# A change to a kernel

A Trainium2 kernel in raw Bass. Each change is traced through the code before it is run; then its result is given, and at the end why.

## The inputs

From the reference program:

~~~python
kernel_name = 'mk_prb_d2_jaxref_r8_62ca04'
~~~

The reference program's inputs, by name, type and shape:

~~~text
L0_attn_x: float32 [4, 256, 256]
L0_attn_Wq: float32 [256, 2048]
L0_attn_bq: float32 [2048]
L0_attn_Wk: float32 [256, 2048]
L0_attn_bk: float32 [2048]
L0_attn_Wv: float32 [256, 2048]
L0_attn_bv: float32 [2048]
L0_attn_Wo: float32 [2048, 256]
L0_attn_bo: float32 [256]
L0_ffn_W: float32 [256, 256]
L0_ffn_bias: float32 [256]
L0_ffn_rw1: float32 [64, 256]
L0_ffn_rb1: float32 [64]
L0_ffn_rw2: float32 [32, 64]
L0_ffn_rb2: float32 [32]
L0_ffn_A: float32 [16, 16, 256]
L0_ffn_B: float32 [16, 256, 16]
L0_ffn_gates: float32 [16]
L1_attn_weight_qkv: float32 [384, 256]
L1_attn_weight_proj: float32 [256, 256]
L1_ffn_Wr: float32 [256, 32]
L1_ffn_Wg: float32 [32, 256, 176]
L1_ffn_Wu: float32 [32, 256, 176]
L1_ffn_Wd: float32 [32, 176, 256]
L1_ffn_Wsg: float32 [256, 704]
L1_ffn_Wsu: float32 [256, 704]
L1_ffn_Wsd: float32 [704, 256]
L1_ffn_Wse: float32 [256, 1]
~~~

## The kernel

This version passes the check below. Parts that the changes do not touch are left out, as marked.

~~~python
from contextlib import ExitStack
import concourse.bass as bass
from concourse import mybir
F32 = mybir.dt.float32
FR = mybir.dt.float32r
BF16 = mybir.dt.bfloat16
U32 = mybir.dt.uint32
ALU = mybir.AluOpType
ACT = mybir.ActivationFunctionType
AX = mybir.AxisListType.X
P = 128
B, T, D = 4, 256, 256
N = B * T
NT = N // P
C = D // P
# ... lines 16 to 24 left out
EXPERT_STEPS += [("turn", 7), ("shared", (8, 0)), ("down", 7), ("shared", (8, 1))]
EXPERT_STEPS += [("shared", (q, k)) for q in (9, 10, 11) for k in range(2)]
PROJ_AFTER = 6
TOPK_FIRST = 6
AHEAD = 11
E0, RANK, HID = 16, 16, 64
H1, D1, G1 = 16, 16, 4
SCALE1 = float(D1) ** -0.5
# ... lines 33 to 38 stand in the diff
SLOTS = E1 * CAP
GR = SLOTS // P
EPG = E1 // GR
EPS = 1e-5
MASKED = -1.0e30
def program(nc, a, out):
    ctx = ExitStack()
    with ctx:
        def sb(name, shape, dt=F32):
            return ctx.enter_context(nc.sbuf_tensor(name, shape, dt))
        def sem(name):
            return ctx.enter_context(nc.semaphore(name))
        pb = [ctx.enter_context(nc.psum_tensor(f"bank{i}", [P, 512], F32)) for i in range(8)]
        ident = sb("ident", [P, P])
        identb = sb("identb", [P, P], BF16)
        maskb = sb("maskb", [P, P], BF16)
        trib = sb("trib", [P, P], BF16)
# ... lines 56 to 61 stand in the diff
        stats = sb("stats", [P, NT, 6])
        mv = sb("mv", [P, NT, 2])
        rstd = sb("rstd", [P, NT])
        at_wa = nc.sbuf_base
        WA = sb("WA", [P, 2, 2, 1024], FR)
        WAF = nc.alloc_sbuf_tensor_at("WAF", [P, 4096], F32, offset=at_wa)
        at0 = nc.sbuf_base
        arena = sb("arena", [P, 35840])
        def region(at, words):
            return arena[:, at:at + words]
        QO = region(0, 16384).rearrange("p (h b t) -> p h b t", h=H, b=B)
        QOb = region(0, 16384).rearrange("p (h b t k) -> p h b t k", h=H, b=B, k=16)
        WQ = region(16384, 4096)
        WQv = WQ.rearrange("p (g c n) -> p g c n", g=4, c=C)
        WOv = WQ.rearrange("p (h n) -> p h n", h=H)
        KVR = region(31744, 1024).rearrange("p (a c n) -> p a c n", a=2, c=C)
        KTf = region(20480, 4096)
# ... lines 79 to 81 left out
        Vf = region(24576, 4096)
# ... lines 83 to 88 left out
        stP = Vf[:, 2304:2816].rearrange("p (o i) -> p o i", o=2)
        stR1 = Vf[0:HID, 2816:3072]
        stR2 = Vf[0:E0, 3072:3136]
        VB = Vf[0:48, 3136:3264]
        bo2 = Vf[:, 3264:3776].rearrange("p (o i) -> p o i", o=2)
        Pb = region(28672, 768).rearrange("p (i n) -> p i n", i=2)
        PTb = region(29440, 768).rearrange("p (i n) -> p i n", i=2)
# ... lines 96 to 105 stand in the diff
        bqs = sb("bqs", [P, H])
        rg = sb("rg", [P, 2, E0])
        HT = region(32768, N)
        lg = sb("lg", [P, NT, E0])
        top = sb("top", [P, NT, 8])
        topi = sb("topi", [P, NT, 8], U32)
        topf = sb("topf", [P, NT, 8])
# ... lines 113 to 115 left out
        WXT = region(33792, 2048).rearrange("p (c n) -> p c n", c=C)
        at1 = nc.sbuf_base
        FRX = sb("FRX", [P, 4096], FR)
        FRF = nc.alloc_sbuf_tensor_at("FRF", [P, 4096], F32, offset=at1)
        WOP = [w.rearrange("p (s h n) -> p s h n", s=2, h=H // 2)
               for w in (FRX[:], WA[:].rearrange("p a s n -> p (a s n)"))]
        OS = nc.alloc_sbuf_tensor_at("OS", [P, 4, 2, H // 2, P], FR, offset=at0 + 4 * 20480)
        up_parts = [(region(0, 2816),), (region(4864, 2816),), (XT[:].rearrange("p c n -> p (c n)")[:, 0:1408], FRF[:, 1536:2944]),
                    (region(24576, 2816),)]
        WGU = [[w.rearrange("p (e c n) -> p e c n", e=EPG // len(ws_), c=C) for w in ws_] for ws_ in up_parts]
        WD = [w.rearrange("p (e c n) -> p e c n", e=EPG, c=2)
              for w in (region(2816, 2048), region(7680, 2048), region(33792, 2048), WAF[:, 2048:4096])]
# ... lines 128 to 131 left out
        SGR = region(9728, 3072).rearrange("p (a c n) -> p a c n", a=2, c=C)
        ACTT = [region(12800 + N * m, N) for m in range(3)] + [WAF[:, 0:N], WAF[:, N:2 * N], region(27648, N)]
        G = region(0, 8192).rearrange("p (j k n) -> p j k n", j=NT, k=K1)
        HTE = region(15872, 512).rearrange("p (i k n) -> p i k n", i=2, k=2)
        QS = region(16384, 3360).rearrange("p (j n) -> p j n", j=NT)
        HE = region(19744, 352).rearrange("p (i n) -> p i n", i=2)
        PR = [region(27648, 1024).rearrange("p (i n) -> p i n", i=4),
              FRF[:, 2944:3968].rearrange("p (i n) -> p i n", i=4)]
        SD = FRF[:, 0:1536].rearrange("p (m n) -> p m n", m=FC)
        AOT = XT
        XE = region(28672, 2048).rearrange("p (c n) -> p c n", c=C)
        SC = region(30720, 512).rearrange("p (f i h j) -> p f i h j", f=2, i=4, h=H1)
        SCf = region(30720, 512).rearrange("p (x j) -> p x j", j=4)
        XN2 = region(31744, 2048).rearrange("p (j n) -> p j n", j=NT)
        AO = XN2
        YE = region(22528, 2048).rearrange("p (g n) -> p g n", g=GR)
# ... lines 148 to 151 left out
        selb = sb("selb", [P, NT, E1], BF16)
        sel = sb("sel", [P, NT, E1])
        tmp1 = sb("tmp1", [P, NT, E1])
        posm = sb("posm", [P, NT, E1])
# ... lines 156 to 162 left out
        rows = nc.dram_tensor("expert_rows", (SLOTS, D), F32, kind="Internal").ap()
# ... lines 164 to 170 left out
        s_wq = [sem(f"wq_loaded{g}") for g in range(4)]
        s_sw = sem("small_weights_loaded")
        s_bo = sem("output_biases_loaded")
        s_kv = sem("kv_weights_loaded")
        s_wo = sem("wo_loaded")
        s_pool = sem("pool_step_done")
        s_const = sem("constants_ready")
        s_pad = sem("padding_ready")
        s_st = sem("ln_stats_done")
        s_var = sem("var_ready")
        s_std = sem("std_ready")
# ... lines 182 to 192 stand in the diff
        s_qf = sem("q_filled")
        s_qa = sem("q_copied_by_act")
        s_qd = sem("q_copied_by_dve")
        s_ht = sem("router_hidden_done")
        s_hs = sem("router_silu_done")
        s_lg = sem("router_logits_done")
        s_lc = sem("router_logits_copied")
# ... lines 200 to 221 left out
        s_sg = sem("shared_up_weights_loaded")
        s_sd = sem("shared_down_weights_loaded")
        s_ew = [sem(f"expert_up_weights_loaded{i}") for i in range(4)]
        s_ed = [sem(f"expert_down_weights_loaded{i}") for i in range(4)]
        s_va2 = sem("var2_ready")
        s_sd2 = sem("std2_ready")
        s_xn2 = sem("xn2_ready")
# ... lines 229 to 235 stand in the diff
        s_qc = sem("qkv_copied")
        s_gh = sem("shared_weight_high_ready")
        s_gl = sem("shared_weight_low_ready")
        s_sf = sem("shared_filled")
        s_ss = sem("shared_silu_done")
        s_sm = sem("shared_product_done")
        s_d1 = sem("gate_logit_differences_ready")
# ... lines 243 to 295 left out
        def _(sp):
            for b in range(B):
                sp.dma_start(X[:, 2 * b:2 * b + 2, :], x_t[:, b]).then_inc(s_x[b], 16)
                if b == 1:
                    sp.dma_start(WQv[:, 0], wq_t[:, :, 0:512]).then_inc(s_wq[0], 16)
            for i, n in enumerate(("bq", "bk", "bv")):
# ... lines 302 to 304 left out
            sp.wait_ge(s_pad, 3)
            sp.dma_start(rb1c[0:HID, :], a["L0_ffn_rb1"].rearrange("(p a) -> p a", a=1)).then_inc(s_r, 16)
            sp.dma_start(rg[:, 0], a["L0_ffn_rb2"][0:E0].partition_broadcast(P)).then_inc(s_r, 16)
            sp.dma_start(rg[:, 1], a["L0_ffn_gates"].partition_broadcast(P)).then_inc(s_r, 16)
            sp.dma_start(WQv[:, 1], wq_t[:, :, 512:1024]).then_inc(s_wq[1], 16)
            sp.dma_start(stW, two(a["L0_ffn_W"])).then_inc(s_sw, 16)
            sp.dma_start(stA, a["L0_ffn_A"].rearrange("(o e) r i -> (e r) o i", o=2)).then_inc(s_sw, 16)
            for o in range(2):
                sp.dma_start(stB[:, o], a["L0_ffn_B"][:, P * o:P * o + P, :].rearrange("e p r -> p e r")).then_inc(s_sw, 16)
            sp.dma_start(stQKV, two(a["L1_attn_weight_qkv"])).then_inc(s_sw, 16)
            sp.dma_start(stP, two(a["L1_attn_weight_proj"])).then_inc(s_sw, 16)
            sp.dma_start(bo2[:, 0], a["L0_attn_bo"].partition_broadcast(P)).then_inc(s_bo, 16)
            sp.dma_start(bo2[:, 1], a["L0_ffn_bias"].partition_broadcast(P)).then_inc(s_bo, 16)
# ... lines 318 to 325 stand in the diff
            load_kv(0)
            sp.wait_ge(s_wl, 4)
            sp.dma_start(WOv, a["L0_attn_Wo"].rearrange("(h d) n -> d h n", d=P)).then_inc(s_wo, 16)
            for p in range(1, PAIRS):
                sp.wait_ge(s_wl, 4 + p)
                load_kv(p)
            sp.wait_ge(s_pd, 1)
            for i, n in enumerate(("Wsg", "Wsu")):
# ... lines 334 to 338 left out
            for g in range(GR):
                e, i = slice(EPG * g, EPG * g + EPG), g % PLACES
                if g == 2:
                    sp.wait_ge(s_l2, NT)
                    sp.wait_ge(s_qk, NT)
# ... lines 344 to 346 left out
                for k, n in enumerate(("Wg", "Wu")):
                    w = a["L1_ffn_" + n][e].rearrange("e (c p) n -> p e c n", p=P)
                    m = EPG // len(WGU[i])
                    for h, part in enumerate(WGU[i]):
                        sp.dma_start(part[:, :, :, F1 * k:F1 * k + F1], w[:, m * h:m * h + m]).then_inc(s_ew[i], 16)
# ... lines 352 to 372 left out
        @block.gpsimd
        def _(pool):
            steps = [0]
            def step(ins):
                ins.then_inc(s_pool, 1)
                steps[0] += 1
                pool.wait_ge(s_pool, steps[0])
# ... lines 380 to 386 stand in the diff
            pool.tensor_copy(identb[:], ident[:]).then_inc(s_const, 1)
            step(pool.memset(maskb[:], 0.0))
            pool.affine_select(out=maskb[:], in_=maskb[:], compare_op=ALU.is_ge, fill=MASKED, base=0,
                               pattern=[[-1, P]], channel_multiplier=1).then_inc(s_const, 1)
            pool.iota(iota[:], [[1, 32]], base=0, channel_multiplier=0,
                      allow_small_or_imprecise_dtypes=True).then_inc(s_const, 1)
            pool.memset(onesb[:], 1.0).then_inc(s_const, 1)
            pool.wait_ge(s_const, 5)
            pool.affine_select(out=trib[:], in_=onesb[:], compare_op=ALU.is_ge, fill=0.0, base=0,
                               pattern=[[1, P]], channel_multiplier=-1).then_inc(s_const, 1)
            pool.wait_ge(s_wh, 1)
            pool.tensor_tensor(WA[:, 0, 1], WQ[:, 0:1024], WA[:, 0, 0].bitcast(F32), ALU.subtract).then_inc(s_wl, 1)
            pool.wait_ge(s_bo, 96)
            step(pool.tensor_tensor(bo2[:, 0], bo2[:, 0], bo2[:, 1], ALU.add))
            for j in range(NT):
# ... lines 402 to 408 stand in the diff
            pool.memset(HTE, 0.0).then_inc(s_pe, 1)
# ... lines 410 to 415 stand in the diff
                    if k == 0:
                        pool.wait_ge(s_qc, NT - 1 + f)
                    if m >= 2:
                        pool.wait_ge(s_sr, m - 1)
                    kk = QS[:, 2 * k + f, 0:QKV].rearrange("p (g n) -> p g n", g=G1)[:, :, None, GW - 2 * D1:GW - D1].to_broadcast([P, G1, 4, D1])
                    for i in range(k, 4):
                        q = QS[:, 2 * i + f, 0:QKV].rearrange("p (g n) -> p g n", g=G1)[:, :, 0:4 * D1].rearrange("p g (r d) -> p g r d", r=4)
# ... lines 423 to 426 left out
            for f in range(2):
                pool.wait_ge(s_ap, 1)
                for i in range(4):
                    j = 2 * i + f
                    for k in range(i + 1):
                        v = QS[:, 2 * k + f, 0:QKV].rearrange("p (g n) -> p g n", g=G1)[:, :, None, GW - D1:GW].to_broadcast([P, G1, 4, D1])
                        p = SC[:, f, i, :, k].rearrange("p (g r) -> p g r", g=G1)[:, :, :, None].to_broadcast([P, G1, 4, D1])
                        dst = AO[:, j] if k == 0 else pvt[:]
                        pool.tensor_tensor(dst.rearrange("p (g r d) -> p g r d", g=G1, r=4), p, v, ALU.mult).then_inc(s_pv, 1)
# ... lines 436 to 447 left out
        @block.scalar
        def _(act):
            def w_high(n, raw):
                if n >= 2:
                    act.wait_ge(s_qf, 8 * (n - 1)) if n < 6 else act.wait_ge(s_kf, 8 * (n - 5))
                nc.scalar.activation(WA[:, n % 2, 0], raw, ACT.Copy).then_inc(s_wh, 1)
            def deviations(half):
# ... lines 455 to 469 stand in the diff
                act.wait_ge(s_qf, n + 1)
                nc.scalar.activation(QOb[:, :, 2 * half:2 * half + 2, :, blk].rearrange("p h b t -> p b h t"),
                                     pb[n % 4][:].rearrange("p (b h t) -> p b h t", b=2, h=H),
                                     ACT.Identity, bias=bqs[:, blk:blk + 1], scale=SCALE).then_inc(s_qa, 1)
            def weight_copy(n, dst, src):
                act.wait_ge(s_t, n)
                nc.scalar.activation(dst, src, ACT.Copy).then_inc(s_tc, 1)
            for g in range(4):
                if g < 3:
                    act.wait_ge(s_wq[g + 1], 16)
                    w_high(g + 1, WQv[:, g + 1])
                else:
                    act.wait_ge(s_kv, 32)
                    w_high(4, KVR.rearrange("p a c n -> p (a c n)"))
                for n in range(8 * g, 8 * g + 8, 2):
                    q_copy(n)
# ... lines 486 to 492 stand in the diff
                    for half in range(2):
# ... lines 494 to 506 stand in the diff
            for f in range(4):
                act.wait_ge(s_wxt, f + 1)
                nc.scalar.activation(WXT[:, f // 2, 512 * (f % 2):512 * (f % 2) + 512], pb[4 + f % 2][:], ACT.Copy).then_inc(s_wxc, 1)
            act.wait_ge(s_kv, 96)
            w_high(6, KVR.rearrange("p a c n -> p (a c n)"))
            def exps(u):
                i = u % 2
# ... lines 514 to 520 left out
            def t_copy(u):
# ... lines 522 to 524 left out
                nc.scalar.activation(PTb[:, u % 2], pb[2 + u % 2][:, 0:384], ACT.Copy).then_inc(s_Tc, 1)
# ... lines 526 to 530 left out
            def wo_high(n):
# ... lines 532 to 535 left out
                nc.scalar.activation(WOP[n // 4][:, 0, 2 * (n % 4):2 * (n % 4) + 2], WOv[:, 2 * n:2 * n + 2], ACT.Copy).then_inc(s_woh, 1)
            def o_high(n):
# ... lines 538 to 543 left out
                nc.scalar.activation(OS[:, n % 4, 0], QO[:, 8 * (n % 2):8 * (n % 2) + 8, j // 2, P * (j % 2):P * (j % 2) + P],
                                     ACT.Copy).then_inc(s_oh, 1)
# ... lines 546 to 548 left out
            for u in range(UNITS):
# ... lines 550 to 557 left out
                if u in O_AT:
                    o_high(O_AT[u])
                if u % 8 == 5 and u // 8 + 3 < PAIRS:
                    act.wait_ge(s_kv, 32 * (u // 8 + 4))
                    w_high(4 + u // 8 + 3, KVR.rearrange("p a c n -> p (a c n)"))
            o_copy(UNITS - 1)
            def t2_copy(j):
# ... lines 565 to 575 stand in the diff
                nc.scalar.activation(SG[:, m % 2, 0], SGR[:, :, :, P * m:P * m + P], ACT.Copy).then_inc(s_gh, 1)
            o_high(3)
            for j in range(NT):
                if 2 * j + 4 < 2 * NT:
                    o_high(2 * j + 4)
                if j >= 1:
                    t2_copy(j - 1)
# ... lines 583 to 596 left out
            def xr_high(i):
                act.wait_ge(s_yh, 2 * NT)
                act.wait_ge(s_xn2, 4 * i + 4)
                nc.scalar.activation(XRh[:, 4 * i:4 * i + 4], XN2[:, 4 * i:4 * i + 4], ACT.Copy).then_inc(s_xr, 1)
# ... lines 601 to 611 left out
            nc.scalar.activation(sig[:], QS[:, :, QKV + E1], ACT.Exp, scale=-1.0).then_inc(s_e1, 1)
            for half in range(2):
                act.wait_ge(s_di, NT)
                nc.scalar.activation(XE[:, 0, 512 * half:512 * half + 512], pb[4 + half][:], ACT.Copy).then_inc(s_xe, 1)
# ... lines 616 to 618 left out
            for what, n in EXPERT_STEPS:
# ... lines 620 to 630 left out
                if what == "turn":
# ... lines 632 to 634 left out
                    nc.scalar.activation(HTE[:, n % 2, 0], pb[6][:, 0:P], ACT.Copy)
                    nc.scalar.activation(HTE[0:F1 - P, n % 2, 1], pb[6][0:F1 - P, P:2 * P], ACT.Copy).then_inc(s_ec, 1)
            for f in range(4):
                act.wait_ge(s_at, f + 1)
                nc.scalar.activation(AOT[:, f // 2, 512 * (f % 2):512 * (f % 2) + 512], pb[4 + f][:], ACT.Copy).then_inc(s_ac, 1)
        @block.tensor
        def _(pe):
            def mm3(dst, wh, wl, xh, xl, start, stop):
                pe.matmul(dst, wh, xl, start=start, stop=False)
                pe.matmul(dst, wl, xh, start=False, stop=False)
                return pe.matmul(dst, wh, xh, start=False, stop=stop)
# ... lines 646 to 651 left out
                        pe.wait_ge(s_xn, j + 1)
                    ins = pe.transpose(pb[4 + f][:, P * i:P * i + P], XN[:, j, P * c:P * c + P], ident[:])
                ins.then_inc(s_xt, 1)
            def router_turn():
                pe.wait_ge(s_r, 80)
                for c in range(C):
                    pe.transpose(pb[5][:, HID * c:HID * c + HID], stR1[:, P * c:P * c + P], ident[0:HID, 0:HID])
# ... lines 659 to 668 stand in the diff
                pe.wait_ge(s_vc, 2)
                for j in range(NT):
                    ins = pe.matmul(pb[4][:, E0 * j:E0 * j + E0], HT[:, P * j:P * j + P], R2T[:], start=True, stop=True)
                ins.then_inc(s_lg, 1)
            def square(bank, st):
                for c in range(C):
                    for o in range(2):
                        ins = pe.transpose(pb[bank][:, 256 * c + P * o:256 * c + P * o + P], st[:, o, P * c:P * c + P], ident[:])
                ins.then_inc(s_t, 1)
            def queries(n):
# ... lines 679 to 685 left out
                xs = slice(512 * half, 512 * half + 512)
                for c in range(C):
                    pe.wait_ge(s_xtl, 2 * half + c + 1)
                    ins = mm3(pb[n % 4][:], wh[:, c, P * blk:P * blk + P], wl[:, c, P * blk:P * blk + P],
                              XTh[:, c, xs], XTl[:, c, xs], c == 0, c == C - 1)
                ins.then_inc(s_qf, 1)
            tokens_turn(0)
            tokens_turn(1)
            queries(0)
            queries(1)
# ... lines 696 to 702 stand in the diff
            router_turn()
            for n in range(4, 8):
                queries(n)
            router_hidden()
            for n in range(8, 16):
                queries(n)
            router_logits()
            pe.wait_ge(s_sw, 96)
            square(5, stW)
            square(6, stA)
            square(7, stBf)
# ... lines 714 to 719 stand in the diff
                ins.then_inc(s_t, 1)
            square(7, stP)
            for n in range(24, 32):
                queries(n)
            def experts_in():
# ... lines 725 to 733 stand in the diff
                if c == 0:
                    pe.wait_ge(s_lc, 1)
                else:
                    pe.wait_ge(s_wxc, 2)
                for half in range(2):
                    for i in range(4):
                        ins = pe.transpose(pb[4 + half][:, P * i:P * i + P], WXA[:, 4 * half + i, P * c:P * c + P], ident[:])
                    ins.then_inc(s_wxt, 1)
            def fill(n):
# ... lines 743 to 751 left out
                if f < 4:
                    hh, xs = f // 2, slice(512 * (f % 2), 512 * (f % 2) + 512)
                    for c in range(C):
                        ins = mm3(bank[:], wh[:, 0, c, P * hh:P * hh + P], wl[:, 0, c, P * hh:P * hh + P],
                                  XTh[:, c, xs], XTl[:, c, xs], c == 0, c == C - 1)
                else:
                    for i in range(2):
                        j = 2 * (f - 4) + i
                        for c in range(C):
                            ins = mm3(bank[:, 256 * i:256 * i + 256], XTh[:, c, P * j:P * j + P], XTl[:, c, P * j:P * j + P],
# ... lines 762 to 783 left out
                pe.wait_ge(s_Tc, u + 1)
                if u >= 2:
                    pe.wait_ge(s_Oc, u - 1)
                o = pb[4 + u % 2][:, 0:256]
                pe.matmul(o, V[:, p % 2, 2 * b, P * hh:P * hh + P], PTb[:, u % 2, 0:256], start=True, stop=False)
                pe.matmul(o[:, 128:256], V[:, p % 2, 2 * b + 1, P * hh:P * hh + P], PTb[:, u % 2, 256:384],
                          start=False, stop=True).then_inc(s_O, 1)
# ... lines 791 to 806 stand in the diff
                if j < 2:
# ... lines 808 to 816 stand in the diff
                pe.wait_ge(s_ol, place(n))
                pe.wait_ge(s_wol, 4 * k + 4)
                for h in range(4 * part, 4 * part + 4):
                    ins = mm3(pb[y_bank(j)][:, 0:D], OS[:, n % 4, 0, h], OS[:, n % 4, 1, h],
                              WOP[k][:, 0, h], WOP[k][:, 1, h], False, k == 1 and h == H // 2 - 1)
                if part == 1:
                    ins.then_inc(s_yh, 1)
            FIRST_OUT = {54: lambda: out_small(0, 0), 55: lambda: out_small(0, 1),
# ... lines 825 to 831 stand in the diff
                    experts_in()
                if n == 3:
                    experts_turn(0)
                if n == 5:
                    experts_turn(1)
            pe.wait_ge(s_wxa, NT)
            pe.wait_ge(s_wxc, 4)
# ... lines 839 to 869 left out
            def shared_up(q, k):
# ... lines 871 to 873 left out
                pe.wait_ge(s_l2, 4 * half + 4)
                pe.wait_ge(s_h2, 4 * half + 4)
                if q >= 2:
                    pe.wait_ge(s_sm if k else s_ss, q - 1)
                xs = slice(512 * half, 512 * half + 512)
                for c in range(C):
                    ins = mm3(pb[2 * (q % 2) + k][:], SG[:, m % 2, 0, k, c], SG[:, m % 2, 1, k, c],
                              XTh[:, c, xs], XTl[:, c, xs], c == 0, c == C - 1)
# ... lines 882 to 893 left out
            pe.wait_ge(s_qc, NT)
            for j in range(NT):
                for i in range(j + 1):
                    ins = pe.matmul(pb[6][:, E1 * j:E1 * j + E1], (trib if i == j else onesb)[:], selb[:, i],
# ... lines 898 to 901 left out
            for j in range(NT):
# ... lines 903 to 905 left out
                for k in range(4):
                    c, half = k // 2, k % 2
                    for n, xr in enumerate((XRh, XRl)):
# ... lines 909 to 911 left out
            def expert_up(g):
# ... lines 913 to 920 left out
                for c in range(C):
                    for e in range(EPG):
                        s = slice(CAP * (EPG * g + e), CAP * (EPG * g + e) + CAP)
# ... lines 924 to 932 left out
            def expert_down(g):
# ... lines 934 to 939 left out
                for k in range(2):
                    for e in range(EPG):
                        ins = pe.matmul(pb[7][CAP * e:CAP * e + CAP, 0:D], HTE[:, g % 2, k, CAP * e:CAP * e + CAP],
                                        WD[g % PLACES][:, e, k], start=(k == 0), stop=(k == 1), skip_group_check=True)
                ins.then_inc(s_dn, 1)
            def shared_down(j):
                if j >= 4:
                    pe.wait_ge(s_x2, j - 3)
                for m in range(FC):
                    ins = pe.matmul(pb[j % 4][:, 0:D], ACTT[m][:, P * j:P * j + P], SD[:, m], start=(m == 0), stop=(m == FC - 1))
# ... lines 950 to 973 left out
            for j in range(NT):
                if j >= 4:
                    pe.wait_ge(s_pa, j - 3)
                for c in range(C):
                    ins = pe.matmul(pb[4 + j % 4][:, 0:D], AOT[:, c, P * j:P * j + P], projT[:, c], start=(c == 0), stop=(c == C - 1))
                ins.then_inc(s_fo, 1)
        @block.vector
        def _(dve):
# ... lines 982 to 986 left out
            def stats_of(half):
                js = range(4 * half, 4 * half + 4)
                for j in js:
                    dve.wait_ge(s_x[j // 2], 16)
                    nc.vector.bn_stats(stats[:, j], X[:, j]).then_inc(s_st, 1)
                dve.wait_ge(s_st, 4 * half + 4)
                for j in js:
                    ins = nc.vector.bn_aggr(mv[:, j], stats[:, j])
                step(ins)
                nc.vector.tensor_scalar(mv[:, 4 * half:4 * half + 4, 1], mv[:, 4 * half:4 * half + 4, 1], EPS, None,
                                        ALU.add).then_inc(s_var, 1)
            def norm(half):
                dve.wait_ge(s_std, half + 1)
                step(nc.vector.reciprocal(rstd[:, 4 * half:4 * half + 4], rstd[:, 4 * half:4 * half + 4]))
                for j in range(4 * half, 4 * half + 4):
                    nc.vector.tensor_scalar(XN[:, j], X[:, j], mv[:, j, 0:1], rstd[:, j:j + 1],
                                            ALU.subtract, ALU.mult).then_inc(s_xn, 1)
            def w_low(n, raw):
                if n >= 2:
                    dve.wait_ge(s_qf, 8 * (n - 1)) if n < 6 else dve.wait_ge(s_kf, 8 * (n - 5))
                dve.wait_ge(s_wh, n + 1)
                nc.vector.tensor_tensor(WA[:, n % 2, 1], raw, WA[:, n % 2, 0].bitcast(F32), ALU.subtract).then_inc(s_wl, 1)
            kvraw = KVR.rearrange("p a c n -> p (a c n)")
            wqraw = lambda g: WQ[:, 1024 * g:1024 * g + 1024]
# ... lines 1011 to 1024 stand in the diff
            dve.wait_ge(s_vc, 1)
# ... lines 1026 to 1031 stand in the diff
                dve.wait_ge(s_r, 80)
                step(nc.vector.tensor_tensor(rg[:, 0], rg[:, 0], rg[:, 1], ALU.add))
                dve.wait_ge(s_lg, 1)
                nc.vector.tensor_tensor(lg[:], pb[4][:, 0:NT * E0].rearrange("p (j e) -> p j e", j=NT),
                                        rg[:, 0:1].to_broadcast([P, NT, E0]), ALU.add).then_inc(s_lc, 1)
                dve.wait_ge(s_lc, 1)
                for j in range(NT):
                    ins = nc.vector.max(top[:, j], lg[:, j])
# ... lines 1040 to 1044 left out
                nc.vector.tensor_tensor(p01[:, 0], top[:, :, 1], top[:, :, 0], ALU.subtract).then_inc(s_df, 1)
# ... lines 1046 to 1049 left out
                                        pb[n % 4][:].rearrange("p (b h t) -> p b h t", b=2, h=H),
                                        SCALE, bqs[:, blk:blk + 1], ALU.mult, ALU.add).then_inc(s_qd, 1)
            def chosen(k):
                return (iota[:, None, 0:E0].to_broadcast([P, NT, E0]), topf[:, :, k:k + 1].to_broadcast([P, NT, E0]))
            for g in range(4):
                if g == 3:
                    w_low(4, kvraw)
                elif g >= 1:
# ... lines 1058 to 1065 stand in the diff
                    step(nc.vector.reciprocal(p01[:, 0], p01[:, 0]))
                    step(nc.vector.tensor_tensor(p01[:, 1], p01[:, 1], p01[:, 0], ALU.mult))
                    dve.wait_ge(s_const, 4)
                    for k in range(2):
                        i, t = chosen(k)
                        dst = coef if k == 0 else tmpk
                        step(nc.vector.tensor_tensor(dst[:], i, t, ALU.is_equal))
                        step(nc.vector.tensor_tensor(dst[:], dst[:], p01[:, k, :, None].to_broadcast([P, NT, E0]), ALU.mult))
# ... lines 1074 to 1080 left out
            def fill_copy(n):
# ... lines 1082 to 1091 left out
                if f < 4:
                    hh, ts = f // 2, slice(512 * (f % 2), 512 * (f % 2) + 512)
# ... lines 1094 to 1122 left out
            def wo_low(n):
                dve.wait_ge(s_woh, n + 1)
                k, hs = n // 4, slice(2 * (n % 4), 2 * (n % 4) + 2)
                nc.vector.tensor_tensor(WOP[k][:, 1, hs], WOv[:, 2 * n:2 * n + 2], WOP[k][:, 0, hs].bitcast(F32), ALU.subtract).then_inc(s_wol, 1)
            def o_low(n):
                j = n // 2
                dve.wait_ge(s_oh, place(n))
                nc.vector.tensor_tensor(OS[:, n % 4, 1], QO[:, 8 * (n % 2):8 * (n % 2) + 8, j // 2, P * (j % 2):P * (j % 2) + P],
                                        OS[:, n % 4, 0].bitcast(F32), ALU.subtract).then_inc(s_ol, 1)
# ... lines 1132 to 1136 left out
                    wo_low(WO_AT.index(u))
                if u in O_AT:
                    o_low(O_AT[u])
                if u + AHEAD < UNITS:
                    fill_copy(u + AHEAD)
                if u % 8 == 5 and u // 8 + 3 < PAIRS:
                    w_low(4 + u // 8 + 3, kvraw)
# ... lines 1144 to 1150 stand in the diff
                    ins = nc.vector.max(top1[:, j], QS[:, j, QKV:QKV + E1])
                step(ins)
                for j in range(j0, j1):
                    ins = nc.vector.max_index(topi1[:, j], top1[:, j], QS[:, j, QKV:QKV + E1])
                step(ins)
                step(nc.vector.tensor_copy(topf1[:, j0:j1], topi1[:, j0:j1]))
                for k in range(K1):
# ... lines 1158 to 1164 left out
            def g_low(m):
                dve.wait_ge(s_gh, m + 1)
                nc.vector.tensor_tensor(SG[:, m % 2, 1].rearrange("p a c n -> p (a c) n"),
                                        SGR[:, :, :, P * m:P * m + P].rearrange("p a c n -> p (a c) n"),
                                        SG[:, m % 2, 0].bitcast(F32).rearrange("p a c n -> p (a c) n"), ALU.subtract).then_inc(s_gl, 1)
# ... lines 1170 to 1175 left out
            for j in range(NT):
                if 2 * j + 4 < 2 * NT:
                    o_low(2 * j + 4)
                if j >= 1:
                    xt_low(j - 1)
# ... lines 1181 to 1184 left out
                nc.vector.tensor_tensor(X[:, j], pb[y_bank(j)][:, 0:D], X[:, j], ALU.add).then_inc(s_x1, 1)
# ... lines 1186 to 1188 left out
                nc.vector.tensor_scalar(mv[:, j, 1:2], mv[:, j, 1:2], EPS, None, ALU.add).then_inc(s_va2, 1)
                dve.wait_ge(s_sd2, j + 1)
                step(nc.vector.reciprocal(rstd[:, j:j + 1], rstd[:, j:j + 1]))
                nc.vector.tensor_scalar(XN2[:, j], X[:, j], mv[:, j, 0:1], rstd[:, j:j + 1], ALU.subtract, ALU.mult).then_inc(s_xn2, 1)
                if 2 * j + 5 < 2 * NT:
                    o_low(2 * j + 5)
                if j == TOPK_FIRST:
# ... lines 1196 to 1204 stand in the diff
                dve.wait_ge(s_ss, q + 1)
                dve.wait_ge(s_sf, 2 * q + 2)
                nc.vector.tensor_tensor(dst, dst, pb[2 * (q % 2) + 1][:], ALU.mult).then_inc(s_sm, 1)
            def slots_of(j):
                if j >= 2:
                    dve.wait_ge(s_di, j - 1)
                nc.vector.tensor_tensor(DM[:, j % 2].rearrange("p (e c) -> p e c", e=E1),
                                        posm[:, j, :, None].to_broadcast([P, E1, CAP]),
                                        iota[:, None, :].to_broadcast([P, E1, CAP]), ALU.is_equal).then_inc(s_dm, 1)
            def xr_low(i):
                dve.wait_ge(s_xr, i + 1)
                nc.vector.tensor_tensor(XRl[:, 4 * i:4 * i + 4], XN2[:, 4 * i:4 * i + 4], XRh[:, 4 * i:4 * i + 4].bitcast(F32),
                                        ALU.subtract).then_inc(s_xrl, 1)
            shared_product(0)
            sum_products(1)
            dve.wait_ge(s_qc, NT)
# ... lines 1221 to 1224 left out
            step(nc.vector.tensor_tensor(posm[:], pb[6][:, 0:NT * E1].rearrange("p (j e) -> p j e", j=NT), sel[:], ALU.mult))
# ... lines 1226 to 1230 left out
            nc.vector.tensor_tensor(w4[:], top1[:, :, 0:K1], top1[:, :, 0:1].to_broadcast([P, NT, K1]), ALU.subtract).then_inc(s_d1, 1)
# ... lines 1232 to 1242 left out
            nc.vector.tensor_tensor(SCf, SCf, mx1[:, :, None].to_broadcast([P, 128, 4]), ALU.subtract).then_inc(s_am, 1)
# ... lines 1244 to 1257 left out
            def place_with(k):
                full = [P, NT, E1]
# ... lines 1260 to 1269 left out
            for what, n in EXPERT_STEPS:
# ... lines 1271 to 1279 left out
                if what == "down":
                    dve.wait_ge(s_dn, n + 1)
                    nc.vector.tensor_copy(YE[:, n], pb[7][:, 0:D]).then_inc(s_ye, 1)
# ... lines 1283 to 1288 left out
            def add_shared(j):
                dve.wait_ge(s_sh, j + 1)
                nc.vector.scalar_tensor_tensor(out=X[:, j], in0=pb[j % 4][:, 0:D], scalar=sig[:, j:j + 1], in1=X[:, j],
# ... lines 1292 to 1303 left out
            def add_attention(j):
# ... lines 1305 to 1308 left out
                nc.vector.tensor_tensor(X[:, j], pb[4 + j % 4][:, 0:D], X[:, j], ALU.add).then_inc(s_pa, 1)
# ... lines 1310 to 1319 left out
_INS = ['L0_attn_x', 'L0_attn_Wq', 'L0_attn_bq', 'L0_attn_Wk', 'L0_attn_bk', 'L0_attn_Wv', 'L0_attn_bv', 'L0_attn_Wo',
        'L0_attn_bo', 'L0_ffn_W', 'L0_ffn_bias', 'L0_ffn_rw1', 'L0_ffn_rb1', 'L0_ffn_rw2', 'L0_ffn_rb2', 'L0_ffn_A',
        'L0_ffn_B', 'L0_ffn_gates', 'L1_attn_weight_qkv', 'L1_attn_weight_proj', 'L1_ffn_Wr', 'L1_ffn_Wg', 'L1_ffn_Wu',
        'L1_ffn_Wd', 'L1_ffn_Wsg', 'L1_ffn_Wsu', 'L1_ffn_Wsd', 'L1_ffn_Wse']
def kernel(**inputs):
# ... lines 1325 to 1333 left out
    out = nc.dram_tensor("out", (B, T, D), F32, kind="ExternalOutput").ap()
# ... lines 1335 to 1337 left out
~~~

## The check

Each version is built for the chip and then run in the instruction-level simulator with its race detector on. The run must end, and the outputs must be finite and agree with the reference within bounds. A version can fail by a data race, a semaphore race, a deadlock, NaN or inf, wrong values, a read of memory that it has not written, or a refusal by the build. The simulator fills memory that was never written with NaN and refuses most reads of bytes that still belong to an earlier tile.

## Change 1, to the kernel above

~~~diff
--- before.py
+++ after.py
@@ -33,6 +33,7 @@
 GW = (H1 // G1 + 2) * D1
 QKV = G1 * GW
 E1, K1, CAP = 32, 4, 32
+QN = QKV + E1 + 2
 F1, FS = 176, 704
 FC = 6
 FP = FC * P
@@ -56,6 +57,7 @@
         onesb = sb("onesb", [P, P], BF16)
         iota = sb("iota", [P, 32])
         X = sb("X", [P, NT, D])
+        at_xt = nc.sbuf_base
         XT = sb("XT", [P, C, N])
         XTh = sb("XTh", [P, C, N], FR)
         XTl = sb("XTl", [P, C, N], FR)
@@ -96,10 +98,14 @@
         nmax = sb("nmax", [P, 2, 2])
         psumr = sb("psumr", [P, 2, 2])
         rinv = sb("rinv", [P, 2, 2])
-        WT, AT, B2 = (region(30208 + 512 * i, 512).rearrange("p (c n) -> p c n", c=C) for i in range(3))
-        QW = sb("QW", [P, C, QKV + E1 + 1])
+        WTh, WTl, ATh, ATl = (nc.alloc_sbuf_tensor_at(f"WA0_{i}", [P, C, D], FR, offset=at_xt + 2048 * i) for i in range(4))
+        B2 = region(31232, 512).rearrange("p (c n) -> p c n", c=C)
+        QWh = sb("QWh", [P, C, QN], FR)
+        QWl = nc.alloc_sbuf_tensor_at("QWl", [P, C, QN], FR, offset=at0 + 4 * 30208)
+        QR = sb("QR", [P, C, E1 + 1])
         projT = sb("projT", [P, C, D])
-        R1T = sb("R1T", [P, C, P])
+        R1Th = sb("R1Th", [P, C, P], FR)
+        R1Tl = nc.alloc_sbuf_tensor_at("R1Tl", [P, C, P], FR, offset=at0 + 4 * 30720)
         R2T = sb("R2T", [P, E0])
         rb1c = sb("rb1c", [P, 1])
         VC = sb("VC", [P, 48])
@@ -182,11 +188,11 @@
         s_xn = sem("xn_ready")
         s_xb = sem("x_biased")
         s_xt = sem("xn_transposed")
-        s_xtc = sem("xt_copied")
         s_xth = sem("xt_high_ready")
         s_xtl = sem("xt_low_ready")
         s_t = sem("weights_transposed")
         s_tc = sem("transposed_weights_copied")
+        s_tl = sem("transposed_weights_low_ready")
         s_vc = sem("bias_columns_ready")
         s_wh = sem("weight_high_ready")
         s_wl = sem("weight_low_ready")
@@ -229,7 +235,6 @@
         s_xr = sem("xn2_high_ready")
         s_xrl = sem("xn2_low_ready")
         s_t2 = sem("xn2_transposed")
-        s_c2 = sem("xn2_transpose_copied")
         s_h2 = sem("xn2_transpose_high_ready")
         s_l2 = sem("xn2_transpose_low_ready")
         s_qk = sem("qkv_done")
@@ -318,8 +323,8 @@
             for g in (2, 3):
                 sp.dma_start(WQv[:, g], wq_t[:, :, 512 * g:512 * g + 512]).then_inc(s_wq[g], 16)
             for c in range(C):
-                sp.dma_start(QW[:, c, QKV:QKV + E1], a["L1_ffn_Wr"][P * c:P * c + P, :]).then_inc(s_bo, 16)
-                sp.dma_start(QW[:, c, QKV + E1:QKV + E1 + 1], a["L1_ffn_Wse"][P * c:P * c + P, :]).then_inc(s_bo, 16)
+                sp.dma_start(QR[:, c, 0:E1], a["L1_ffn_Wr"][P * c:P * c + P, :]).then_inc(s_bo, 16)
+                sp.dma_start(QR[:, c, E1:E1 + 1], a["L1_ffn_Wse"][P * c:P * c + P, :]).then_inc(s_bo, 16)
             def load_kv(p):
                 sp.dma_start(KVR[:, 0], wk_t[:, :, 256 * p:256 * p + 256]).then_inc(s_kv, 16)
                 sp.dma_start(KVR[:, 1], wv_t[:, :, 256 * p:256 * p + 256]).then_inc(s_kv, 16)
@@ -380,7 +385,10 @@
             step(pool.memset(ident[:], 0.0))
             pool.affine_select(out=ident[:], in_=ident[:], compare_op=ALU.not_equal, fill=1.0, base=0,
                                pattern=[[-1, P]], channel_multiplier=1).then_inc(s_const, 1)
-            pool.memset(R1T[:], 0.0).then_inc(s_pad, 1)
+            pool.memset(R1Th[:].bitcast(F32), 0.0)
+            pool.memset(R1Tl[:].bitcast(F32), 0.0)
+            pool.memset(QWh[:, :, QN - 1:QN].bitcast(F32), 0.0)
+            pool.memset(QWl[:, :, QN - 1:QN].bitcast(F32), 0.0).then_inc(s_pad, 1)
             pool.memset(R2T[:], 0.0).then_inc(s_pad, 1)
             pool.memset(rb1c[:], 0.0).then_inc(s_pad, 1)
             pool.wait_ge(s_const, 1)
@@ -402,7 +410,6 @@
                 pool.wait_ge(s_xn, j + 1)
                 pool.tensor_tensor(X[:, j], X[:, j], bo2[:, 0], ALU.add).then_inc(s_xb, 1)
             pool.wait_ge(s_ol, 2 * NT)
-            pool.memset(region(30720, 512), MASKED).then_inc(s_pad, 1)
             pool.memset(SGR[:, :, :, FS:FP], 0.0).then_inc(s_pd, 1)
             for i in range(2):
                 pool.memset(WD[i][:, :, 1], 0.0).then_inc(s_pe, 1)
@@ -410,6 +417,8 @@
             pool.wait_ge(s_yh, 2 * NT)
             pool.memset(SD[:, FC - 1], 0.0).then_inc(s_ps, 1)
             pool.memset(WD[2][:, :, 1], 0.0).then_inc(s_pe, 1)
+            pool.wait_ge(s_qk, NT)
+            pool.memset(region(30720, 512), MASKED).then_inc(s_pad, 1)
             for f in range(2):
                 for k in range(4):
                     m = 4 * f + k
@@ -455,15 +464,14 @@
                 act.wait_ge(s_var, half + 1)
                 nc.scalar.activation(rstd[:, 4 * half:4 * half + 4], mv[:, 4 * half:4 * half + 4, 1], ACT.Sqrt).then_inc(s_std, 1)
             deviations(0)
-            act.wait_ge(s_wq[0], 16)
-            w_high(0, WQv[:, 0])
             for f in range(4):
                 half, c = f // 2, f % 2
                 if f == 2:
+                    act.wait_ge(s_wq[0], 16)
+                    w_high(0, WQv[:, 0])
                     deviations(1)
                 act.wait_ge(s_xt, f + 1)
                 nc.scalar.activation(XTh[:, c, 512 * half:512 * half + 512], pb[4 + f][:], ACT.Copy).then_inc(s_xth, 1)
-                nc.scalar.activation(XT[:, c, 512 * half:512 * half + 512], pb[4 + f][:], ACT.Copy).then_inc(s_xtc, 1)
             act.wait_ge(s_vc, 2)
             def q_copy(n):
                 blk, half = 4 * (n // 8) + n % 4, n // 4 % 2
@@ -486,7 +494,7 @@
                     if n == 2:
                         act.wait_ge(s_t, 2)
                         act.wait_ge(s_pad, 3)
-                        nc.scalar.activation(R1T[:, :, 0:HID], pb[5][:, 0:2 * HID].rearrange("p (c n) -> p c n", c=C), ACT.Copy).then_inc(s_tc, 1)
+                        nc.scalar.activation(R1Th[:, :, 0:HID], pb[5][:, 0:2 * HID].rearrange("p (c n) -> p c n", c=C), ACT.Copy).then_inc(s_tc, 1)
                         nc.scalar.activation(R2T[0:HID, :], pb[5][0:HID, 256:256 + E0], ACT.Copy).then_inc(s_tc, 1)
                 if g == 0:
                     act.wait_ge(s_r, 80)
@@ -494,13 +502,15 @@
                         act.wait_ge(s_ht, half + 1)
                         nc.scalar.activation(HT[:, 512 * half:512 * half + 512], pb[6 + half][:], ACT.Silu, bias=rb1c[:]).then_inc(s_hs, 1)
                 if g == 1:
-                    for i, dst in enumerate((WT, AT, B2)):
+                    for i, dst in enumerate((WTh[:], ATh[:], B2)):
                         weight_copy(3 + i, dst.rearrange("p c n -> p (c n)"), pb[5 + i][:])
                 if g == 2:
                     act.wait_ge(s_df, 1)
                     nc.scalar.activation(p01[:, 1], p01[:, 0], ACT.Exp).then_inc(s_ex, 1)
-                    weight_copy(6, QW[:, 0, 0:QKV], pb[5][:, 0:QKV])
-                    weight_copy(7, QW[:, 1, 0:QKV], pb[6][:, 0:QKV])
+                    weight_copy(6, QWh[:, 0, 0:QKV], pb[5][:, 0:QKV])
+                    weight_copy(7, QWh[:, 1, 0:QKV], pb[6][:, 0:QKV])
+                    act.wait_ge(s_bo, 96)
+                    nc.scalar.activation(QWh[:, :, QKV:QN - 1], QR[:], ACT.Copy).then_inc(s_tc, 1)
                     weight_copy(8, projT[:].rearrange("p c n -> p (c n)"), pb[7][:])
             act.wait_ge(s_kv, 64)
             w_high(5, KVR.rearrange("p a c n -> p (a c n)"))
@@ -565,11 +575,10 @@
                 js = slice(P * j, P * j + P)
                 act.wait_ge(s_t2, j + 1)
                 src = pb[4 + j % 2][:, 0:D].rearrange("p (c n) -> p c n", c=C)
-                nc.scalar.activation(XT[:, :, js], src, ACT.Copy).then_inc(s_c2, 1)
                 nc.scalar.activation(XTh[:, :, js], src, ACT.Copy).then_inc(s_h2, 1)
             def q_out(j):
                 act.wait_ge(s_qk, j + 1)
-                nc.scalar.activation(QS[:, j, 0:QKV + E1 + 1], pb[6 + j % 2][:, 0:QKV + E1 + 1], ACT.Copy).then_inc(s_qc, 1)
+                nc.scalar.activation(QS[:, j, 0:QN - 1], pb[6 + j % 2][:, 0:QN - 1], ACT.Copy).then_inc(s_qc, 1)
             def g_high(m):
                 if m >= 2:
                     act.wait_ge(s_sf, 2 * shared.index((m - 2, 1)) + 2)
@@ -659,10 +668,11 @@
                 pe.transpose(pb[5][0:HID, 256:256 + E0], stR2, ident[0:E0, 0:E0]).then_inc(s_t, 1)
             def router_hidden():
                 pe.wait_ge(s_tc, 2)
+                pe.wait_ge(s_tl, 1)
                 for half in range(2):
+                    xs = slice(512 * half, 512 * half + 512)
                     for c in range(C):
-                        ins = pe.matmul(pb[6 + half][:], R1T[:, c], XT[:, c, 512 * half:512 * half + 512],
-                                        start=(c == 0), stop=(c == C - 1))
+                        ins = mm3(pb[6 + half][:], R1Th[:, c], R1Tl[:, c], XTh[:, c, xs], XTl[:, c, xs], c == 0, c == C - 1)
                     ins.then_inc(s_ht, 1)
             def router_logits():
                 pe.wait_ge(s_hs, 2)
@@ -696,7 +706,7 @@
             tokens_turn(2)
             tokens_turn(3)
             pe.wait_ge(s_vb, 48)
-            pe.wait_ge(s_xtc, 1)
+            pe.wait_ge(s_xtl, 1)
             pe.transpose(pb[4][:, 0:48], VB, ident[0:48, 0:48]).then_inc(s_t, 1)
             queries(2)
             queries(3)
@@ -714,6 +724,7 @@
             for n in range(16, 24):
                 queries(n)
             pe.wait_ge(s_tc, 5)
+            pe.wait_ge(s_tl, 3)
             for c in range(C):
                 for o in range(3):
                     ins = pe.transpose(pb[5 + c][:, P * o:P * o + P], stQKV[:, o, P * c:P * c + P], ident[:])
@@ -725,9 +736,10 @@
                 pe.wait_ge(s_qa, 16)
                 pe.wait_ge(s_qd, 16)
                 for j in range(NT):
+                    js = slice(P * j, P * j + P)
                     for c in range(C):
-                        ins = pe.matmul(pb[j // 2][:, 256 * (j % 2):256 * (j % 2) + 256], XT[:, c, P * j:P * j + P],
-                                        AT[:, c], start=(c == 0), stop=(c == C - 1))
+                        ins = mm3(pb[j // 2][:, 256 * (j % 2):256 * (j % 2) + 256], XTh[:, c, js], XTl[:, c, js],
+                                  ATh[:, c], ATl[:, c], c == 0, c == C - 1)
                     ins.then_inc(s_xa, 1)
             def experts_turn(c):
                 pe.wait_ge(s_wxa, NT)
@@ -791,16 +803,17 @@
             def turn2(j):
                 pe.wait_ge(s_xn2, j + 1)
                 if j >= 2:
-                    pe.wait_ge(s_h2, j - 1)
+                    pe.wait_ge(s_l2, j - 1)
                 for c in range(C):
                     ins = pe.transpose(pb[4 + j % 2][:, P * c:P * c + P], XN2[:, j, P * c:P * c + P], ident[:])
                 ins.then_inc(s_t2, 1)
             def qkv(j):
-                pe.wait_ge(s_c2, j + 1)
+                pe.wait_ge(s_h2, j + 1)
+                pe.wait_ge(s_l2, j + 1)
                 pe.wait_ge(s_x1, j + 1) if j < 2 else pe.wait_ge(s_qc, j - 1)
+                js = slice(P * j, P * j + P)
                 for c in range(C):
-                    ins = pe.matmul(pb[6 + j % 2][:, 0:QKV + E1 + 1], XT[:, c, P * j:P * j + P], QW[:, c],
-                                    start=(c == 0), stop=(c == C - 1))
+                    ins = mm3(pb[6 + j % 2][:, 0:QN], XTh[:, c, js], XTl[:, c, js], QWh[:, c], QWl[:, c], c == 0, c == C - 1)
                 ins.then_inc(s_qk, 1)
             def out_small(j, part):
                 dst, t = pb[y_bank(j)][:, 0:D], slice(P * j, P * j + P)
@@ -808,9 +821,11 @@
                     pe.wait_ge(s_kc, 8 * PAIRS - 1 + j)
                 elif j >= 6:
                     pe.wait_ge(s_x1, j - 3)
-                l, r = ((XT, WT), (WXT, B2))[part]
-                pe.matmul(dst, l[:, 0, t], r[:, 0], start=(part == 0), stop=False)
-                pe.matmul(dst, l[:, 1, t], r[:, 1], start=False, stop=False)
+                for c in range(C):
+                    if part == 0:
+                        mm3(dst, XTh[:, c, t], XTl[:, c, t], WTh[:, c], WTl[:, c], c == 0, False)
+                    else:
+                        pe.matmul(dst, WXT[:, c, t], B2[:, c], start=False, stop=False)
             def out_heads(n, part):
                 j, k = n // 2, n % 2
                 pe.wait_ge(s_oh, place(n))
@@ -825,7 +840,8 @@
                          56: lambda: out_small(1, 0), 57: lambda: out_small(1, 1),
                          58: lambda: out_heads(0, 0), 59: lambda: out_heads(0, 1),
                          60: lambda: out_heads(2, 0), 61: lambda: out_heads(2, 1)}
-            pe.wait_ge(s_tc, 8)
+            pe.wait_ge(s_tc, 9)
+            pe.wait_ge(s_tl, 6)
             for n in range(AHEAD):
                 fill(n)
                 if n == 1:
@@ -1011,14 +1027,13 @@
             def tokens_low(f):
                 half, c = f // 2, f % 2
                 xs = slice(512 * half, 512 * half + 512)
-                dve.wait_ge(s_xtc, f + 1)
                 dve.wait_ge(s_xth, f + 1)
-                nc.vector.tensor_tensor(XTl[:, c, xs], XT[:, c, xs], XTh[:, c, xs].bitcast(F32), ALU.subtract).then_inc(s_xtl, 1)
+                nc.vector.tensor_tensor(XTl[:, c, xs], pb[4 + f][:], XTh[:, c, xs].bitcast(F32), ALU.subtract).then_inc(s_xtl, 1)
             stats_of(0)
             norm(0)
-            stats_of(1)
             tokens_low(0)
             tokens_low(1)
+            stats_of(1)
             norm(1)
             dve.wait_ge(s_t, 1)
             nc.vector.tensor_copy(VC[:], pb[4][:, 0:48]).then_inc(s_vc, 1)
@@ -1026,6 +1041,10 @@
             nc.vector.tensor_scalar(bqs[:], VC[:, 0:H], SCALE, None, ALU.mult).then_inc(s_vc, 1)
             tokens_low(2)
             tokens_low(3)
+            def weight_low(n, dst, src, high):
+                dve.wait_ge(s_tc, n)
+                nc.vector.tensor_tensor(dst, src, high.bitcast(F32), ALU.subtract).then_inc(s_tl, 1)
+            flat = lambda w: w[:].rearrange("p c n -> p (c n)")
             dve.wait_ge(s_wl, 1)
             w_low(1, wqraw(1))
             def router():
@@ -1058,8 +1077,17 @@
                     w_low(g + 1, wqraw(g + 1))
                 for n in range(8 * g + 1, 8 * g + 8, 2):
                     q_copy(n)
+                    if n == 3:
+                        dve.wait_ge(s_pad, 3)
+                        weight_low(1, R1Tl[:, :, 0:HID], pb[5][:, 0:2 * HID].rearrange("p (c n) -> p c n", c=C), R1Th[:, :, 0:HID])
                 if g == 1:
                     router()
+                    weight_low(3, flat(WTl), pb[5][:], flat(WTh))
+                    weight_low(4, flat(ATl), pb[6][:], flat(ATh))
+                if g == 2:
+                    for c in range(C):
+                        weight_low(6 + c, QWl[:, c, 0:QKV], pb[5 + c][:, 0:QKV], QWh[:, c, 0:QKV])
+                    weight_low(8, QWl[:, :, QKV:QN - 1], QR[:], QWh[:, :, QKV:QN - 1])
                 if g == 2:
                     dve.wait_ge(s_ex, 1)
                     step(nc.vector.tensor_scalar(p01[:, 0], p01[:, 1], 1.0, None, ALU.add))
@@ -1144,7 +1172,8 @@
             def xt_low(j):
                 js = slice(P * j, P * j + P)
                 dve.wait_ge(s_h2, j + 1)
-                nc.vector.tensor_tensor(XTl[:, :, js], XT[:, :, js], XTh[:, :, js].bitcast(F32), ALU.subtract).then_inc(s_l2, 1)
+                nc.vector.tensor_tensor(XTl[:, :, js], pb[4 + j % 2][:, 0:D].rearrange("p (c n) -> p c n", c=C),
+                                        XTh[:, :, js].bitcast(F32), ALU.subtract).then_inc(s_l2, 1)
             def top_k(j0, j1, s_done):
                 full = [P, j1 - j0, E1]
                 for j in range(j0, j1):
@@ -1196,9 +1225,9 @@
                     dve.wait_ge(s_qc, TOPK_FIRST)
                     top_k(0, TOPK_FIRST, False)
             g_low(1)
+            xt_low(NT - 1)
             dve.wait_ge(s_pad, 4)
             sum_products(0)
-            xt_low(NT - 1)
             def shared_product(q):
                 m, half = shared[q]
                 dst = ACTT[m][:, 512 * half:512 * half + 512]
~~~

### Trace

1. The diff in order.
 - `QN` = 384+32+2 = 418.
 - `at_xt` marks XT's start. `WTh, WTl, ATh, ATl` are laid over XT.
 - `QWh` and `R1Th` are new FR tensors. `QWl` sits at arena word 30208, `R1Tl` at 30720, and `QR` holds the raw router columns.
 - `s_xtc` and `s_c2` go, `s_tl` comes.
 - SP loads into `QR`. Pool zeroes R1Th, R1Tl and the last columns of QWh and QWl; the MASKED memset moves behind `s_qk`.
 - ACT: `w_high(0)` moves, the XT copies go, and a QR copy is added (`s_tc` 8).
 - PE: four products become `mm3`, and waits change to `s_xtl`, `s_tl`, `s_h2`, `s_l2`, `s_tc` 9.
 - DVE: low parts are now taken from PSUM banks 4 to 7, `weight_low` is added, and `tokens_low` and `xt_low(NT-1)` move.

2. Overlay on XT. Each tensor is 2·256·4 = 2048 bytes, and four make 8192, which equals XT's 2·1024·4. Who else uses those bytes? The `WGU[2]` load waits `s_l2` NT and `s_qk` NT. Qkv(7) follows the last `out_small` on PE, whose matmuls complete in order, so WTh and WTl are no longer read. AOT is written at the end. Printed code no longer writes XT early.

3. QWl holds 2·418 = 836 words, 30208 to 31043. R1Tl holds 256 words, 30720 to 30975, so they overlap. Pool's two QWl words are 30208+417 = 30625 and 31043, both outside R1Tl. The second QWl half, from 30626, is first written by `weight_low(7,...)` behind `s_tc` 7, hence `s_t` 7. PE gives that after `router_hidden`, the last R1Tl reader. B2 starts at 31232 and PTb ends at 30208. Whether XN or another early buffer covers word 30625 is in the omitted lines.

4. Does SC, 30720 to 31231, destroy QWl before qkv ends? The memset follows `pool.wait_ge(s_qk, NT)`. DVE's `s_pad` 4 is 3+1. XE, reaching word 30719, is written after `s_di` NT, later still.

5. Pool's first three memsets carry no increment; the fourth does. Each Q7 core takes instructions in order, and an instruction completes when all eight cores have signalled, so `s_pad` 3 covers them. ACT and DVE both wait `s_pad` 3 before writing R1Th and R1Tl.

6. Start-up cycle? PE's queries(0) needs `s_xtl` 2 and `s_wl` 1. DVE runs tokens_low(0),(1) after `s_xth` 1,2, which ACT gives before any second-half wait. ACT then runs `w_high(0)` before `deviations(1)` and `s_xt` 3. DVE reaches stats_of(1), giving `s_var` 2, then norm(1) with `s_std` 2. PE proceeds to tokens_turn(2),(3). No cycle forms.

7. Bank reuse after tokens. Bank 4: the VB transpose waits `s_xtl` 1. Bank 5: router_turn follows queries(2),(3), which waited `s_xtl` 2. Banks 6 and 7: router_hidden follows queries(4..7), which waited `s_xtl` 4. All are closed.

8. Counts. `s_tc`: R1Th 1, R2T 2, WTh 3, ATh 4, B2 5, QWh 6 and 7, QR 8, projT 9. `s_tl`: R1 1, WT 2, AT 3, QW 4 and 5, QR 6. PE waits `s_tl` 1, 3, 6 and `s_tc` 9. `weight_low(8,...)` waits for exactly the QR copy, which itself followed `s_bo` 96 = 6·16. Banks 5 and 6 are rewritten after `s_tl` 3.

9. Two readers of one bank? ACT issues the R1Th copy from `pb[5][:, 0:2 * HID]` (`s_tc` 1), then at once the R2T copy from `pb[5][0:HID, 256:256 + E0]` (`s_tc` 2). DVE's `weight_low(1, ...)` waits only `s_tc` 1 and reads bank 5 on the same quadrants. Nothing orders DVE's read with the R2T read. The Trainium skill's PSUM page counts ScalarE-read against VectorE-read on one bank and quadrant as a collision. The bytes are disjoint and both are reads, so an ordinary data-race test would see no conflict. Whether the detector counts read against read is not shown. DVE first does q_copy(3), 512 columns from `s_qf` 4, about 650 ns. ACT's R1Th and R2T copies follow router_turn in a similar span, so overlap is possible but not sure. This stays open as a B risk.

10. Other ACT and DVE pairs. weight_low(3) reads bank 5 while ACT reads 6 and 7; weight_low(6) reads 5 while ACT reads 6; weight_low(7) reads 6 while ACT reads QR and 7. xt_low(j) follows `s_h2` j+1, and ACT's next copy uses the other bank of 4 and 5. Only step 9 stands out.

11. Layer 1 cycle? turn2(j) waits `s_l2` j-1, i.e. xt_low(j-2), run in DVE iteration j-1. qkv(5) needs `s_l2` 6, given in iteration 6 before `top_k` waits `s_qc` 6. qkv(7) needs xt_low(7), which now precedes `dve.wait_ge(s_pad, 4)`. In the old place this would have closed a cycle through `s_qk`. It follows g_low(1), so ACT must run g_high(1) before q_out(7); that order is in omitted lines.

12. XTh as operand. t2_copy(j) overwrites columns js after turn2(j), which follows `s_xn2`, `s_x1`, `s_yh` and so out_small(j) on PE. No early overwrite.

13. Values. `mm3(dst, XTh, XTl, WTh, WTl)` sums high·low, low·high, high·high, with start on c==0 only. The padding column 417 is zero in both parts, and q_out copies 0:417 into QS rows of 420 words. 418 fp32 fit a 512-word bank.

14. Operands. DVE subtractions take at most one PSUM input and write SBUF. Pool touches only SBUF. Zeros are written through `bitcast(F32)` into FR tensors; whether the build objects to such a producer the Trainium skill does not say. SBUF grows by 8+264 = 272 bytes, which is small.

15. Weighing. No certain fault is found. The riskiest new access is DVE's read of bank 5 beside the R2T copy, closed only if read-read sharing is not counted as a conflict. Next come the unseen order of g_high(1) and q_out(7), and the FR memsets. The overlays, the counts and the moved waits fit each other, with `pool.wait_ge(s_qk, NT)` closing the QWl overlay. A pass is the likelier forecast, with a bank conflict as the main alternative.

Verdict before the run: it passes the check (chance of passing: 66 in 100).

### Result

The version failed with a data race.

~~~text
PsumBankConflict: PSUM bank conflict (core 0): DVE READ(bank5) and the earlier Activation READ(bank5) both use PSUM bank 5, partitions 0-31, and nothing orders them: the earlier instruction is Activation instruction #12 and engine DVE is only synchronized with Activation instructions through #11.
Prior Instruction I-487 : ACT Activation out=[dt.float32@R2T_set:[[16, 64], [1, 16]]] in=[dt.float32@bank5_set+256:[[512, 64], [1, 16]], 0, 1, 0] func=ActivationFunctionType.Copy  update:S[transposed_weights_copied]++1
Current Instruction I-4829 : DVE TensorTensor wait:S[transposed_weights_copied]>=1 out=[dt.float32r@R1Tl_55_set:[[256, 128], [128, 2], [1, 64]]] in=[dt.float32@bank5_set:[[512, 128], [1, 128]], dt.float32@R1Th_set:[[256, 128], [128, 2], [1, 64]]] op=AluOpType.subtract  update:S[transposed_weights_low_ready]++1
~~~

## Trying a fix

Step 9 found this fault: the DVE TensorTensor writing R1Tl waits `transposed_weights_copied` for 1, while Activation #12, the R2T copy still reading bank 5, raises it to 2. The repair tried here is to supply a wait for 2; every later `weight_low` reads a bank whose last Activation read it already counts.

~~~diff
--- before.py
+++ after.py
@@ -1080,5 +1080,5 @@
                     if n == 3:
                         dve.wait_ge(s_pad, 3)
-                        weight_low(1, R1Tl[:, :, 0:HID], pb[5][:, 0:2 * HID].rearrange("p (c n) -> p c n", c=C), R1Th[:, :, 0:HID])
+                        weight_low(2, R1Tl[:, :, 0:HID], pb[5][:, 0:2 * HID].rearrange("p (c n) -> p c n", c=C), R1Th[:, :, 0:HID])
                 if g == 1:
                     router()
~~~

With the wait at 2, both Activation reads of bank 5 end before DVE's read starts. ACT issues the R2T copy right behind the R1Th copy with no wait on DVE between them, so no cycle can form, and no count changes. What remains is what the stop may have hidden: the early padding write at word 30625, the moved MASKED memset and the left-out layer 1 order. A pass is the likelier end. Chance of passing: 76 in 100.

The patched version passed the check.

The run confirms that waiting for 2 cures the fault and that no second fault stops the simulated version, which was not run on a chip. It gives up only the overlap of DVE's bank 5 read with the R2T copy; no part of the change is undone. One phrase is too wide: not "every later `weight_low` reads a bank", since `weight_low(8, ...)` subtracts from `QR[:]`, in SBUF.

## Why change 1 failed

The rule that decides is per bank and quadrant, not per byte: the Trainium skill's PSUM page counts a ScalarE read against a VectorE read as a collision, and the check applies the same rule. In the passing kernel ACT alone read these router columns of bank 5.

On a chip the harm comes when the two reads overlap: the skill reports status 1004 and mostly wrong data for colliding readers. Whether they would overlap here is a matter of timing.

The trace in hindsight. Step 9 found the exact pair and then left it open: "Whether the detector counts read against read is not shown." The same step had just cited the rule that counts reads against reads, so the safe reading was that the race detector could apply it. The step then weighed durations ("possible but not sure"), although the check asks whether anything orders the two accesses, which a timing estimate cannot answer. Step 15 carried this over and forecast a pass.

These counts of steps 1, 3 and 8 hold on a recount: `QN` 418, Pool's QWl words 30625 and 31043, `s_tc` up to 9, `s_tl` up to 6, `s_bo` 96. Step 10 is right that the later ACT and DVE pairs use different banks or ordered reads. The two secondary doubts of step 15, the order of `g_high(1)` and `q_out(7)` and the memsets through `bitcast(F32)`, stand unchanged in the patched version, so neither fails the check.

To carry over. When a change lets another engine access a PSUM bank, list every access of the other engines to that bank and quadrant, reads and disjoint columns included, and check that each is ordered before or after the new access. Where one semaphore does this, the value awaited must cover the last of the accesses that are to come first.
